# A change to a kernel

A Trainium2 kernel in raw Bass. Each change is traced through the code before it is run; then its result is given, and at the end why.

## The inputs

From the reference program:

~~~python
kernel_name = 'mk_adj_preln_d4_adj_r2_7f5823'
~~~

The reference program's inputs, by name, type and shape:

~~~text
x: float32 [4096, 128]
adj: float32 [4096, 4096]
L0_gnn_weight: float32 [128, 128]
L0_gnn_bias: float32 [128]
L1_gnn_beta: float32 [1]
L2_gnn_W: float32 [128, 128]
L2_gnn_b: float32 [128]
L3_gnn_kernels: float32 [2, 128, 64]
L3_gnn_att_kernels: float32 [2, 128]
~~~

## The kernel

This version passes the check below. Parts that the changes do not touch are left out, as marked.

~~~python
from contextlib import ExitStack
import concourse.bass as bass
from concourse import mybir
P = 128
F = 128
N = 4096
T = N // P
HEADS = 2
FH = F // HEADS
NB = 512
J = N // NB
GRID = P // HEADS
LN_EPS = 1e-5
COS_EPS = 1e-7
F32_MIN = -3.4028234663852886e38
ALU = mybir.AluOpType
ACT = mybir.ActivationFunctionType
F32 = mybir.dt.float32
BF16 = mybir.dt.bfloat16
FP8 = mybir.dt.float8e4
I32 = mybir.dt.int32
U8 = mybir.dt.uint8
AX_X = mybir.AxisListType.X
RMAX = bass.bass_isa.ReduceOp.max
class Tally:
    def __init__(self, sem):
        self.sem, self.n = sem, 0
    def up(self, ins):
        ins.then_inc(self.sem, 1)
        self.n = self.n + 1
        return ins
    def wait(self, eng):
        eng.wait_ge(self.sem, self.n)
class looped:
    def __init__(self, eng, count, *tallies):
        self.eng, self.count, self.tallies = eng, count, tallies
    def __enter__(self):
        self.cm = self.eng.Fori(0, self.count)
        i = self.cm.__enter__()
        self.base = [t.n for t, _ in self.tallies]
        for (t, per), b in zip(self.tallies, self.base):
            t.n = i * per + b
        return i
    def __exit__(self, *exc):
        r = self.cm.__exit__(*exc)
        for (t, per), b in zip(self.tallies, self.base):
            t.n = b + self.count * per
        return r
def build(nc, x, adj_t, w0, b0, beta, w2t, b2, k3, att, out):
    with ExitStack() as ctx:
        def sb(name, shape, dt):
            return ctx.enter_context(nc.sbuf_tensor(name, shape, dt))
        sems = {}
        def sem(name):
            if name not in sems:
                sems[name] = ctx.enter_context(nc.semaphore(name))
            return sems[name]
        table = nc.dram_tensor("v_table", (N, F), F32).ap()
        deg_dram = nc.dram_tensor("deg_rows", (N,), F32).ap()
        adj8 = sb("adj8", [P, T, N], FP8)
        ONE8 = 56.0
        adj_u8 = adj8[:].bitcast(U8)
        arena = sb("arena", [P, 73984 // 4], F32)
        def view(at, nbytes, dt):
            v = arena[:, at // 4:(at + nbytes) // 4]
            return v if dt == F32 else v.bitcast(dt)
        SPLIT_W = 3 * F + 2
        x0 = view(0, 16384, F32).rearrange("p (i f) -> p i f", f=F)
        ht0 = view(24704, 16384, F32)
        gs = view(0, 24704, BF16).rearrange("p (t c) -> p t c", c=SPLIT_W)
        ring0 = view(41088, 8192, F32).rearrange("p (b c) -> p b c", c=NB)
        STAGES, TQ, NQ = 4, 4, 256
        stage = view(49408, 16384, F32).rearrange("p (s t n) -> p s t n", s=STAGES, n=NQ)
        vring = view(24704, 1024, F32).rearrange("p (b f) -> p b f", b=2)
        xr = view(0, 16384, F32).rearrange("p (i f) -> p i f", f=F)
        ht = view(16384, 16384, F32)
        tp = view(32768, 16384, F32).rearrange("p (t f) -> p t f", f=F)
        dt_ = view(32768, 16384, F32)
        hp = view(32768, 16640, F32).rearrange("p (t c) -> p t c", c=130)
        gs2 = view(32768, 24704, BF16).rearrange("p (t c) -> p t c", c=SPLIT_W)
        vt = view(49408, 16384, F32)
        norm_bc = view(49408, 16384, F32)
        work = view(65792, 8192, F32).rearrange("p (b c) -> p b c", c=NB)
        junk = view(65792, 8192, BF16)[:, 0:2048]
        over_j = sb("over_j", [P, NB], BF16)[:]
        ind = view(49408, 4096, FP8).rearrange("p (t k) -> p t k", k=P)
        rows = view(53504, 12288, F32).rearrange("p (r h n) -> p r h n", r=3, n=NB)
        ident = sb("ident", [P, P], F32)
        ident_bf = sb("ident_bf", [P, P], BF16)
# ... lines 90 to 95 left out
        small = sb("small", [P, 512], F32)
# ... lines 97 to 99 left out
        degs = small[:, 288:320]
        degp = small[:, 320:352]
        none = small[:, 352:384]
        normp = small[:, 384:416]
        misc = small[:, 416:512]
        eps_col = misc[:, 0:1]
        beta_col = misc[:, 1:2]
        nbeta = misc[:, 2:3]
# ... lines 108 to 114 left out
        rinv2 = misc[:, 21:25]
        s_col = misc[:, 25:27]
        tneigh = sb("tneigh", [P, T * HEADS], F32)[:].rearrange("p (t h) -> p t h", h=HEADS)
        column = sb("column", [P, 2, T], BF16)
        grid = sb("grid", [P, GRID], F32)
        over_raw = view(53504, 4096, U8)
        over = view(49408, 4096, U8)
# ... lines 122 to 125 left out
        ps = ctx.enter_context(nc.psum_tensor("ps", [P, 8, NB], F32))
        x_rows = x.rearrange("(i q) f -> q i f", q=P)
        out_rows = out.rearrange("(i q) f -> q i f", q=P)
        adj_spread = adj_t.rearrange("(p t) n -> p t n", p=P)
        def spread(a, t, k=1):
            v = a.rearrange("f (p t) -> f t p", t=T)
            if isinstance(t, int) and k == 1:
                return v[:, t, :]
            return v[:, bass.ds(t, k), :].rearrange("f o p -> f (o p)")
        QB = N // NQ
        QT = T // TQ
        HB = 4 * NB
        block = ctx.enter_context(nc.Block())
        def wait_reg(eng, s, value):
            eng.wait_ge(s, value)
            eng.sem_inc(sem("waits_passed"), 1)
        def tile(a, i):
            return a[:, bass.ds(i, 1), :].rearrange("p o f -> p (o f)")
        def col(a, i):
            return a[:, bass.ds(i, 1)]
        def blk(a, j, w=NB):
            return a[:, bass.ds(j * w, w)]
        @block.sync
        def _(sp):
            sp.dma_start(x0, x_rows).then_inc(sem("x0_in"), 16)
            for dst, src in ((w0s[:], w0), (w2s[:], w2t),
                             (k3s[:, 0:F].rearrange("p (h f) -> p h f", h=HEADS), k3.rearrange("h d f -> d h f")),
                             (b0s[:], b0.partition_broadcast(P)), (b2s[:], b2.partition_broadcast(P)),
                             (beta_col, beta.partition_broadcast(P))):
                sp.dma_start(dst, src).then_inc(sem("w_in"), 16)
            with sp.Fori(0, QB) as b:
                for q in range(QT):
                    sp.wait_ge(sem("cast"), b * QT + q + 1)
                    sp.dma_start(stage[:, q % STAGES], adj_spread[:, q * TQ:(q + 1) * TQ, bass.ds(b * NQ, NQ)]
                                 ).then_inc(sem(f"adj_in{q % STAGES}"), 16)
            sp.wait_ge(sem("agg0"), T)
            sp.dma_start(xr, x_rows).then_inc(sem("xr_in"), 16)
            sp.wait_ge(sem("agg0_used"), 2 + T)
            with nc.allow_non_contiguous_dma(reason="one word per node, once"):
                sp.dma_start(deg_dram.rearrange("(i q) -> q i", q=P), degs).then_inc(sem("deg_out"), 16)
            sp.wait_ge(sem("deg_out"), 16)
            sp.dma_start(degp, deg_dram.rearrange("(p t) -> p t", p=P)).then_inc(sem("deg_in"), 16)
            for u in range(2):
                sp.wait_ge(sem(f"v_stored{u}"), 16 * (T // 2))
            sp.dma_start(tp, table.rearrange("(p t) f -> p t f", p=P)).then_inc(sem("tp_in"), 16)
            sp.wait_ge(sem("x2"), 1)
            sp.dma_start(work[:, 0, 0:HEADS * F], att.rearrange("h f -> (h f)").partition_broadcast(P)
                         ).then_inc(sem("att_in"), 16)
            sp.wait_ge(sem("x3"), 1)
            sp.dma_start(out_rows, xr).then_inc(sem("out_stored"), 16)
            sp.wait_ge(sem("out_stored"), 16)
        def dve_front(dve, c, tag, src, ring):
            c.wait(dve)
            for i in range(T):
                c.up(nc.vector.bn_stats(stats[:, i, :], src[:, i, :]))
            c.wait(dve)
            for i in range(T):
                c.up(nc.vector.bn_aggr(mv[:, i, :], stats[:, i, :]))
            c.wait(dve)
            nc.vector.memset(eps_col, LN_EPS).then_inc(sem("var" + tag), 1)
            dve.wait_ge(sem("std" + tag), 1)
            c.up(nc.vector.reciprocal(rstd, rstd))
            c.wait(dve)
            with dve.Fori(0, J // 2) as g2:
                for u in range(2):
                    dve.wait_ge(sem("yt" + tag), g2 * 2 + u + 1)
                    for k in range(4):
                        i = g2 * 8 + u * 4 + k
                        ins = nc.vector.tensor_scalar(ring[:, u, k * F:(k + 1) * F], tile(src, i),
                                                      tile(mv, i)[:, 0:1], col(rstd, i), ALU.subtract, ALU.mult)
                    ins.then_inc(sem("y" + tag), 1)
        def pe_front(pe, tag, ring):
            pe.sem_inc(sem("yt" + tag), 2)
            with pe.Fori(0, J // 2) as g2:
                for u in range(2):
                    pe.wait_ge(sem("y" + tag), g2 * 2 + u + 1)
                    pe.wait_ge(sem("ht" + tag), g2 * 2 + u + 1)
                    for k in range(4):
                        ins = nc.tensor.transpose(ps[:, u, k * F:(k + 1) * F], ring[:, u, k * F:(k + 1) * F], ident[:])
                    ins.then_inc(sem("yt" + tag), 1)
        def act_front(act, tag, dst):
            act.sem_inc(sem("ht" + tag), 2)
            act.wait_ge(sem("var" + tag), 1)
            nc.scalar.activation(rstd, mv[:, :, 1], ACT.Sqrt, bias=eps_col).then_inc(sem("std" + tag), 1)
            with act.Fori(0, J // 2) as g2:
                for u in range(2):
                    act.wait_ge(sem("yt" + tag), g2 * 2 + u + 3)
                    nc.scalar.activation(blk(dst, g2 * 2 + u), ps[:, u, :], ACT.Relu).then_inc(sem("ht" + tag), 1)
        def pe_features(pe, tag, h, w):
            pe.wait_ge(sem("ht" + tag), 2 + J)
            for g2 in range(J // 2):
                for u in range(2):
                    pe.wait_ge(sem("g_read" + tag), g2 * 2 + u + 1)
                    for k in range(4):
                        ins = nc.tensor.matmul(ps[:, 2 + u, k * F:(k + 1) * F], spread(h, g2 * 8 + u * 4 + k), w,
                                               start=True, stop=True)
                    ins.then_inc(sem("g" + tag), 1)
        def act_features(act, tag, ring, dst):
            with act.Fori(0, J // 2) as g2:
                for u in range(2):
                    act.wait_ge(sem("g_read" + tag), g2 * 2 + u + 3)
                    nc.scalar.activation(dst[:, bass.ds(g2 * 8 + u * 4, 4), 0:F],
                                         ring[:, u].rearrange("p (k f) -> p k f", f=F), ACT.Copy
                                         ).then_inc(sem("part1" + tag), 1)
        def dve_features(dve, c, tag, ring, dst, scale):
# ... lines 231 to 253 left out
            nc.vector.memset(zero_col, 0.0).then_inc(sem("split" + tag), 1)
        def pe_aggregate(pe, i, u, tag, src, width, credit_wait):
            pe.wait_ge(sem("agg" + tag + "_used"), credit_wait)
            for t in range(T):
                ins = nc.tensor.matmul(ps[:, u, 0:width], adj8[:, t, i * P:(i + 1) * P], src[:, t, 0:width],
                                       start=(t == 0), stop=(t == T - 1))
            ins.then_inc(sem("agg" + tag), 1)
        @block.gpsimd
        def _(pool):
            nc.gpsimd.memset(ident[:], 0.0).then_inc(sem("id0"), 1)
            nc.gpsimd.memset(ones[:], 1.0).then_inc(sem("id0"), 1)
            nc.gpsimd.iota(grid[:], [[1, GRID]], base=0, channel_multiplier=0,
                           allow_small_or_imprecise_dtypes=True).then_inc(sem("id0"), 1)
            pool.wait_ge(sem("id0"), 3)
            nc.gpsimd.affine_select(out=ident[:], in_=ident[:], compare_op=ALU.not_equal, fill=1.0, base=0,
                                    pattern=[[-1, P]], channel_multiplier=1).then_inc(sem("ident"), 1)
            with pool.Fori(0, T // 2) as b:
                for u in range(2):
                    pool.wait_ge(sem("v"), b * 2 + u + 1)
                    pool.dma_start(table[bass.ds((b * 2 + u) * P, P), :], vring[:, u, :]
                                   ).then_inc(sem(f"v_stored{u}"), 16)
            pool.wait_ge(sem("norm_bc"), J)
            pool.wait_ge(sem("normp"), 1)
            for j in range(J):
                for t in range(T):
                    pool.wait_ge(sem("pv1"), j * T + t + 1)
                    nc.gpsimd.tensor_scalar(work[:, t % 4, :], norm_bc[:, j * NB:(j + 1) * NB], normp[:, t:t + 1], COS_EPS,
                                            ALU.mult, ALU.add).then_inc(sem("den1"), 1)
            pool.wait_ge(sem("trange"), 1)
            nc.gpsimd.partition_all_reduce(trange[:, 4:8], trange[:, 0:4], P, RMAX).then_inc(sem("trange_all"), 1)
        @block.scalar
        def _(act):
# ... lines 286 to 294 left out
            with act.Fori(0, J // 2) as g2:
                for u in range(2):
                    act.wait_ge(sem("vt_ps"), g2 * 2 + u + 1)
                    nc.scalar.activation(blk(vt, g2 * 2 + u), ps[:, u, :], ACT.Copy).then_inc(sem("vt"), 1)
            act.sem_inc(sem("column"), 2)
            with act.Fori(0, N // 2) as n2:
                for p2 in range(2):
                    act.wait_ge(sem("row_max"), n2 * 2 + p2 + 1)
                    nc.scalar.activation(column[:, p2, :], adj_u8[:, :, bass.ds(n2 * 2 + p2, 1)].rearrange("p t o -> p (t o)"),
                                         ACT.Copy, scale=1.0 / ONE8).then_inc(sem("column"), 1)
            act_front(act, "1", ht)
            act.sem_inc(sem("hp"), 2)
# ... lines 307 to 312 left out
            act.wait_ge(sem("sumsq"), 1)
            nc.scalar.activation(normp, normp, ACT.Sqrt).then_inc(sem("normp"), 1)
            act.sem_inc(sem("sumsq_bc"), 2)
            with act.Fori(0, J // 2) as g2:
                for u in range(2):
                    act.wait_ge(sem("sumsq_bc"), g2 * 2 + u + 1)
                    nc.scalar.activation(work[:, u, :], blk(ht, g2 * 2 + u), ACT.Square).then_inc(sem("sq"), 1)
                    act.wait_ge(sem("sumsq_bc"), g2 * 2 + u + 3)
                    nc.scalar.activation(blk(norm_bc, g2 * 2 + u), ps[:, u, :], ACT.Sqrt).then_inc(sem("norm_bc"), 1)
            nc.scalar.preload_act_table(ACT.Exp)
            act.wait_ge(sem("beta"), 1)
            with act.Fori(0, J) as j:
                with act.Fori(0, T // 4) as tt:
                    for u in range(4):
                        act.wait_ge(sem("cos1"), j * T + tt * 4 + u + 5)
                        nc.scalar.activation(work[:, u, :], work[:, u, :], ACT.Exp, bias=nbeta, scale=beta_col
                                             ).then_inc(sem("exp1"), 1)
            act_front(act, "2", ht)
            act.wait_ge(sem("deg1"), 1)
            nc.scalar.activation(degs, degs, ACT.Sqrt).then_inc(sem("deg_sqrt"), 1)
            nc.scalar.activation(degp, degp, ACT.Sqrt).then_inc(sem("deg_sqrt"), 1)
            act_features(act, "2", work, gs2)
            act_front(act, "3", ht)
# ... lines 336 to 348 left out
            with act.Fori(0, J) as j:
# ... lines 350 to 358 left out
                with act.Fori(0, T // 2) as tt:
                    for u in range(2):
                        g = j * T + tt * 2 + u
                        act.wait_ge(sem("pv3"), g + 1)
                        for h in range(HEADS):
                            nc.scalar.activation(work[:, 2 * u + h, :], rows[:, 0, h, :], ACT.Exp,
                                                 bias=tile(tneigh, tt * 2 + u)[:, h:h + 1]).then_inc(sem("ez3"), 1)
                    for u in range(2):
                        for h in range(HEADS):
                            act.wait_ge(sem("score3"), j * (T * 2) + tt * 4 + u * 2 + h + 1)
                            nc.scalar.activation(work[:, 2 * u + h, :], work[:, 2 * u + h, :], ACT.Exp
                                                 ).then_inc(sem("exp3"), 1)
        @block.tensor
        def _(pe):
            pe.wait_ge(sem("ident"), 1)
            pe_front(pe, "0", ring0)
            pe.wait_ge(sem("w_in"), 16 * 6)
            pe_features(pe, "0", ht0, w0s[:])
            pe.wait_ge(sem("split0"), 1)
            for b in range(QB):
                pe.wait_ge(sem("cast"), b * QT + STAGES + QT)
                for u in range(2):
                    pe_aggregate(pe, b * 2 + u, u, "0", gs, 3 * F + 1, b * 2 + u + 1)
            pe.wait_ge(sem("tp_in"), 16)
            pe.wait_ge(sem("agg0_used"), 2 + T)
            for g2 in range(J // 2):
# ... lines 385 to 387 left out
                        ins = nc.tensor.transpose(ps[:, u, k * P:(k + 1) * P], tile(tp, g2 * 8 + u * 4 + k), ident[:])
                    ins.then_inc(sem("vt_ps"), 1)
            pe.wait_ge(sem("vt"), 2 + J)
            with pe.Fori(0, N // 2) as n2:
              for p2 in range(2):
                n = n2 * 2 + p2
                for half in range(2):
                    if half == 0:
                        pe.wait_ge(sem("column"), n + 3)
                    pe.wait_ge(sem("mask_used"), n * 2 + half + 1)
                    for t in range(T // 2):
                        tt = half * (T // 2) + t
                        ins = nc.tensor.matmul(ps[:, 4 * half + t // 4, (t % 4) * P:(t % 4 + 1) * P],
                                               column[:, p2, tt:tt + 1].to_broadcast([P, P]), ident_bf[:],
                                               start=True, stop=True)
                    ins.then_inc(sem("mask"), 1)
            pe.wait_ge(sem("pooled"), 1)
            for g2 in range(J // 2):
                for u in range(2):
                    pe.wait_ge(sem("x0"), g2 * 2 + u + 1)
                    for k in range(4):
                        ins = nc.tensor.transpose(ps[:, u, k * P:(k + 1) * P], blk(dt_, g2 * 8 + u * 4 + k, P), ident[:])
# ... lines 410 to 420 left out
                    pe.wait_ge(sem("sq"), g2 * 2 + u + 1)
                    nc.tensor.matmul(ps[:, u, :], ones[:], work[:, u, :], start=True, stop=True
                                     ).then_inc(sem("sumsq_bc"), 1)
            pe.wait_ge(sem("norm_bc"), J)
            pe.wait_ge(sem("hp"), 2 + J)
            pe.sem_inc(sem("pv1"), 4)
            def dots(j, t, u, g):
                pe.wait_ge(sem("cos1"), g + 1)
                nc.tensor.matmul(ps[:, u, :], spread(ht, t), blk(ht, j), start=True, stop=True).then_inc(sem("dot1"), 1)
            def weigh(t, u, g, first, last):
                pe.wait_ge(sem("prob1"), g + 1)
                for s in range(4):
                    ins = nc.tensor.matmul(ps[:, 4 + s, 0:F + 1], work[:, u, s * P:(s + 1) * P], tile(hp, t)[:, 0:F + 1],
                                           start=first, stop=last)
                ins.then_inc(sem("pv1"), 1)
            def block1(j, last_block):
                pe.wait_ge(sem("x1b"), j + 1)
                for t in range(T):
                    weigh(t, t % 4, j * T + t, t == 0, t == T - 1)
                    if t + 4 < T:
                        dots(j, t + 4, t % 4, j * T + t + 4)
                    elif not last_block:
                        dots(j + 1, t + 4 - T, t % 4, j * T + t + 4)
# ... lines 444 to 472 left out
                ins.then_inc(sem("cnt"), 1)
            pe.wait_ge(sem("over"), 1)
            pe.sem_inc(sem("pv3"), 2)
            with pe.Fori(0, J) as j:
# ... lines 477 to 479 left out
                pe.wait_ge(sem("over_j"), j + 1)
                for h in range(HEADS):
                    nc.tensor.matmul(ps[:, 3 * (1 - h), :], head_ones[:, h, :], over_j, start=True, stop=True
                                     ).then_inc(sem("steps"), 1)
                def weigh3(tt, first, last):
                    for u in range(2):
                        pe.wait_ge(sem("prob3"), j * (T * 2) + tt * 4 + u * 2 + 2)
                        for s in range(4):
                            for h in range(HEADS):
                                ins = nc.tensor.matmul(ps[:, 4 + s, h * (FH + 1):(h + 1) * (FH + 1)],
                                                       work[:, 2 * u + h, s * P:(s + 1) * P],
                                                       cp[:, bass.ds(tt * 2 + u, 1), h, :].rearrange("p o f -> p (o f)"),
                                                       start=(first and u == 0 and h == 0),
                                                       stop=(last and u == 1 and h == 1), skip_group_check=True)
                        ins.then_inc(sem("pv3"), 1)
# ... lines 495 to 499 left out
        def _(dve):
            c = Tally(sem("dve_chain"))
            c.up(nc.vector.memset(zero_col, 0.0))
            dve.wait_ge(sem("ident"), 1)
            c.up(nc.vector.tensor_copy(ident_bf[:], ident[:]))
            dve.wait_ge(sem("x0_in"), 16)
# ... lines 506 to 509 left out
            def activate0(b, stored):
                for u in range(2):
                    i = b * 2 + u
                    dve.wait_ge(sem("agg0"), i + 1)
                    if stored is not None:
                        dve.wait_ge(sem(f"v_stored{u}"), stored)
                    c.up(nc.vector.tensor_reduce(vring[:, u, :], ps[:, u, 0:3 * F].rearrange("p (s f) -> p f s", s=3),
                                                 AX_X, ALU.add))
                    nc.vector.tensor_copy(col(degs, i), ps[:, u, 3 * F:3 * F + 1]).then_inc(sem("agg0_used"), 1)
                    c.wait(dve)
                    c.up(nc.vector.tensor_tensor(vring[:, u, :], vring[:, u, :], b0s[:], ALU.add))
                    c.wait(dve)
                    nc.vector.tensor_scalar(vring[:, u, :], vring[:, u, :], 0.0, None, ALU.max).then_inc(sem("v"), 1)
            activate0(0, None)
            with looped(dve, T // 2 - 1, (c, 4)) as b:
                activate0(b + 1, b * 16 + 16)
            dve.wait_ge(sem("agg0_used"), 2 + T)
            c.up(nc.vector.tensor_scalar(none, degs, 0.0, F32_MIN, ALU.is_equal, ALU.mult))
            dve.wait_ge(sem("vt"), 2 + J)
            dve.sem_inc(sem("mask_used"), 2)
            dve.sem_inc(sem("row_max"), 2)
            with dve.Fori(0, N) as n:
                for half in range(2):
                    if half:
                        dve.wait_ge(sem("mask_used"), n * 2 + half + 2)
                    wait_reg(dve, sem("mask"), n * 2 + half + 1)
                    nc.vector.tensor_tensor_reduce(junk, vt[:, half * HB:(half + 1) * HB],
                                                   ps[:, 4 * half:4 * half + 4, :].rearrange("p b n -> p (b n)"), 1.0,
                                                   rowmax if half else 0.0, ALU.mult, ALU.max,
                                                   rowmax2 if half else rowmax).then_inc(sem("mask_used"), 1)
                dve.wait_ge(sem("mask_used"), n * 2 + 4)
                nc.vector.tensor_copy(col(dt_, n), rowmax2).then_inc(sem("row_max"), 1)
            dve.wait_ge(sem("row_max"), 2 + N)
            nc.vector.memset(zero_col, 0.0).then_inc(sem("pooled"), 1)
            dve.wait_ge(sem("xr_in"), 16)
            dve.sem_inc(sem("x0"), 2)
            with dve.Fori(0, J // 2) as g2:
                for u in range(2):
                    dve.wait_ge(sem("pooled_ps"), g2 * 2 + u + 1)
                    for k in range(4):
                        i = g2 * 8 + u * 4 + k
                        ins = nc.vector.scalar_tensor_tensor(tile(xr, i), ps[:, u, k * P:(k + 1) * P], col(none, i),
                                                             tile(xr, i), ALU.add, ALU.add)
                    ins.then_inc(sem("x0"), 1)
            dve.wait_ge(sem("x0"), 2 + J)
            dve_front(dve, c, "1", xr, work)
            dve.wait_ge(sem("hp"), 2 + J)
            c.up(nc.vector.memset(hp[:, :, F], 1.0))
# ... lines 558 to 563 left out
            c.up(nc.vector.tensor_scalar(nbeta, beta_col, -1.0, None, ALU.mult))
            c.wait(dve)
            nc.vector.tensor_tensor(nbeta, nbeta, beta_col, ALU.min).then_inc(sem("beta"), 1)
            dve.sem_inc(sem("cos1"), 4)
            dve.sem_inc(sem("x1b"), 1)
            with looped(dve, J, (c, T + 1)) as j:
                with looped(dve, T // 4, (c, 4)) as tt:
                    def cosines(u):
                        g = j * T + tt * 4 + u
                        w = work[:, u, :]
                        dve.wait_ge(sem("den1"), g + 1)
                        c.up(nc.vector.reciprocal(w, w))
                        dve.wait_ge(sem("dot1"), g + 1)
                        c.wait(dve)
                        nc.vector.tensor_tensor(w, w, ps[:, u, :], ALU.mult).then_inc(sem("cos1"), 1)
                    def masked(u):
                        w = work[:, u, :]
                        dve.wait_ge(sem("exp1"), j * T + tt * 4 + u + 1)
                        nc.vector.tensor_tensor(w, w, adj_u8[:, bass.ds(tt * 4 + u, 1), bass.ds(j * NB, NB)].rearrange(
                            "p o n -> p (o n)"), ALU.mult).then_inc(sem("prob1"), 1)
                    cosines(0)
                    cosines(1)
# ... lines 586 to 671 left out
                dve.wait_ge(sem("cnt"), j + 1)
# ... lines 673 to 678 left out
                nc.vector.tensor_copy(over_j, blk(over, j)).then_inc(sem("over_j"), 1)
# ... lines 680 to 730 left out
def kernel(**inputs):
# ... lines 732 to 748 left out
    args = [nc.dram_tensor(n, a.shape, _mybir.dt.from_np(a.dtype), kind="ExternalInput").ap()
            for n, a in arrays.items()]
    out = nc.dram_tensor("out_0", (4096, 128), _mybir.dt.float32, kind="ExternalOutput").ap()
# ... lines 752 to 755 left out
~~~

## The check

Each version is built for the chip and then run in the instruction-level simulator with its race detector on. The run must end, and the outputs must be finite and agree with the reference within bounds. A version can fail by a data race, a semaphore race, a deadlock, NaN or inf, wrong values, a read of memory that it has not written, or a refusal by the build. The simulator fills memory that was never written with NaN and refuses most reads of bytes that still belong to an earlier tile. The race detector takes semaphore waits and drains, with what follows from them, as order. Queue order serves between TensorE's matmuls and transposes, except in the row-tile case below; on another engine it does not order a compute instruction's write after an earlier compute instruction's read, whatever the distance. It also counts as data races, when nothing orders them, two engines on one PSUM bank and 32-partition quadrant, reads included; two matmuls from different row tiles of one tiling mode into one bank and quadrant; and two Pool instructions in which different Q7 cores both read or both write the same 16 partitions, the cores being counted from each operand's start partition. A wait on an engine's compute instruction covers its earlier compute instructions. Most reads of SBUF or PSUM bytes last written under another tensor's name are refused, padding included.

## Change 1, to the kernel above

~~~diff
--- before.py
+++ after.py
@@ -10,8 +10,14 @@
 NB = 512
 J = N // NB
 GRID = P // HEADS
+CHUNK = 4
+CHUNKS = T // CHUNK
+KEEP = 32
+KEY0 = 134 * P
+GATHERS = 4
 LN_EPS = 1e-5
 COS_EPS = 1e-7
+TINY = 1e-18
 F32_MIN = -3.4028234663852886e38
 ALU = mybir.AluOpType
 ACT = mybir.ActivationFunctionType
@@ -19,9 +25,11 @@
 BF16 = mybir.dt.bfloat16
 FP8 = mybir.dt.float8e4
 I32 = mybir.dt.int32
+U32 = mybir.dt.uint32
 U8 = mybir.dt.uint8
 AX_X = mybir.AxisListType.X
 RMAX = bass.bass_isa.ReduceOp.max
+RADD = bass.bass_isa.ReduceOp.add
 class Tally:
     def __init__(self, sem):
         self.sem, self.n = sem, 0
@@ -55,7 +63,8 @@
             if name not in sems:
                 sems[name] = ctx.enter_context(nc.semaphore(name))
             return sems[name]
-        table = nc.dram_tensor("v_table", (N, F), F32).ap()
+        list_dram = nc.dram_tensor("dense_rows", (2 * N, 1), I32).ap()
+        table = nc.dram_tensor("v_table", (N + 1, F), F32).ap()
         deg_dram = nc.dram_tensor("deg_rows", (N,), F32).ap()
         adj8 = sb("adj8", [P, T, N], FP8)
         ONE8 = 56.0
@@ -71,6 +80,23 @@
         ring0 = view(41088, 8192, F32).rearrange("p (b c) -> p b c", c=NB)
         STAGES, TQ, NQ = 4, 4, 256
         stage = view(49408, 16384, F32).rearrange("p (s t n) -> p s t n", s=STAGES, n=NQ)
+        key_diag = view(41088, 8192, BF16).rearrange("p (t k) -> p t k", k=P)
+        slots = view(65792, 512, F32).rearrange("p (b k) -> p b k", b=2)
+        keys = view(25728, 4096, F32).rearrange("p (i k) -> p i k", k=KEEP)
+        tmp = [view(b, 4096, I32) for b in (0, 4096)]
+        tri = view(8192, 512, F32)
+        flag = view(8704, 128, F32)
+        cnt = view(8832, 128, F32)
+        seen = view(8960, 128, F32)
+        pos = view(9088, 128, I32)
+        posf = view(9216, 128, F32)
+        ids = view(9344, 128, I32)
+        scan = view(9472, 512, F32).rearrange("p (b w i) -> p b w i", b=2, w=2)
+        tile_max = view(9984, 256, F32).rearrange("p (w i) -> p w i", w=2)
+        rows_list = view(0, 16384, I32)[0:1, :]
+        pooled = view(16384, 16384, F32).rearrange("p (i f) -> p i f", f=F)
+        index = view(65792, 4096, I32).rearrange("p (i k) -> p i k", k=KEEP)
+        gathered = view(69888, 2048, F32).rearrange("p (s f) -> p s f", f=F)
         vring = view(24704, 1024, F32).rearrange("p (b f) -> p b f", b=2)
         xr = view(0, 16384, F32).rearrange("p (i f) -> p i f", f=F)
         ht = view(16384, 16384, F32)
@@ -79,10 +105,9 @@
         hp = view(32768, 16640, F32).rearrange("p (t c) -> p t c", c=130)
         gs2 = view(32768, 24704, BF16).rearrange("p (t c) -> p t c", c=SPLIT_W)
         vt = view(49408, 16384, F32)
-        norm_bc = view(49408, 16384, F32)
+        inv_bc = view(49408, 16384, F32)
         work = view(65792, 8192, F32).rearrange("p (b c) -> p b c", c=NB)
-        junk = view(65792, 8192, BF16)[:, 0:2048]
-        over_j = sb("over_j", [P, NB], BF16)[:]
+        junk = view(71936, 2048, U8)
         ind = view(49408, 4096, FP8).rearrange("p (t k) -> p t k", k=P)
         rows = view(53504, 12288, F32).rearrange("p (r h n) -> p r h n", r=3, n=NB)
         ident = sb("ident", [P, P], F32)
@@ -101,6 +126,7 @@
         degp = small[:, 320:352]
         none = small[:, 352:384]
         normp = small[:, 384:416]
+        neg_eps_inv = normp
         misc = small[:, 416:512]
         eps_col = misc[:, 0:1]
         beta_col = misc[:, 1:2]
@@ -115,7 +141,12 @@
         rinv2 = misc[:, 21:25]
         s_col = misc[:, 25:27]
         tneigh = sb("tneigh", [P, T * HEADS], F32)[:].rearrange("p (t h) -> p t h", h=HEADS)
-        column = sb("column", [P, 2, T], BF16)
+        control = sb("control", [P, 4, T], I32)
+        index_now = sb("index_now", [P, GATHERS], I32)[:]
+        best = view(66304, 128, F32)
+        key_col = misc[:, 28:29]
+        column = view(49152, 64, BF16)
+        over_j = small[:, 0:256].bitcast(BF16)
         grid = sb("grid", [P, GRID], F32)
         over_raw = view(53504, 4096, U8)
         over = view(49408, 4096, U8)
@@ -158,8 +189,6 @@
                     sp.wait_ge(sem("cast"), b * QT + q + 1)
                     sp.dma_start(stage[:, q % STAGES], adj_spread[:, q * TQ:(q + 1) * TQ, bass.ds(b * NQ, NQ)]
                                  ).then_inc(sem(f"adj_in{q % STAGES}"), 16)
-            sp.wait_ge(sem("agg0"), T)
-            sp.dma_start(xr, x_rows).then_inc(sem("xr_in"), 16)
             sp.wait_ge(sem("agg0_used"), 2 + T)
             with nc.allow_non_contiguous_dma(reason="one word per node, once"):
                 sp.dma_start(deg_dram.rearrange("(i q) -> q i", q=P), degs).then_inc(sem("deg_out"), 16)
@@ -167,7 +196,12 @@
             sp.dma_start(degp, deg_dram.rearrange("(p t) -> p t", p=P)).then_inc(sem("deg_in"), 16)
             for u in range(2):
                 sp.wait_ge(sem(f"v_stored{u}"), 16 * (T // 2))
-            sp.dma_start(tp, table.rearrange("(p t) f -> p t f", p=P)).then_inc(sem("tp_in"), 16)
+            sp.wait_ge(sem("key_ps"), CHUNKS * T)
+            sp.dma_start(tp, table[0:N].rearrange("(p t) f -> p t f", p=P)).then_inc(sem("tp_in"), 16)
+            sp.wait_ge(sem("row_put"), 16 * T)
+            sp.dma_start(rows_list, list_dram[0:N].rearrange("n o -> o n")).then_inc(sem("rows_in"), 16)
+            sp.wait_ge(sem("pooled"), 1)
+            sp.dma_start(xr, x_rows).then_inc(sem("xr_in"), 16)
             sp.wait_ge(sem("x2"), 1)
             sp.dma_start(work[:, 0, 0:HEADS * F], att.rearrange("h f -> (h f)").partition_broadcast(P)
                          ).then_inc(sem("att_in"), 16)
@@ -267,17 +301,58 @@
             pool.wait_ge(sem("id0"), 3)
             nc.gpsimd.affine_select(out=ident[:], in_=ident[:], compare_op=ALU.not_equal, fill=1.0, base=0,
                                     pattern=[[-1, P]], channel_multiplier=1).then_inc(sem("ident"), 1)
+            nc.gpsimd.iota(key_col, [[0, 1]], base=P, channel_multiplier=1,
+                           allow_small_or_imprecise_dtypes=True).then_inc(sem("key_col"), 1)
+            pool.wait_ge(sem("key_col"), 1)
+            pool.wait_ge(sem("ident"), 1)
+            pool.wait_ge(sem("split0"), 1)
+            for t in range(T):
+                ins = nc.gpsimd.tensor_scalar(key_diag[:, t, :], ident[:], key_col, float(2 ** t), ALU.mult, ALU.mult)
+            ins.then_inc(sem("key_diag"), 1)
             with pool.Fori(0, T // 2) as b:
                 for u in range(2):
                     pool.wait_ge(sem("v"), b * 2 + u + 1)
                     pool.dma_start(table[bass.ds((b * 2 + u) * P, P), :], vring[:, u, :]
                                    ).then_inc(sem(f"v_stored{u}"), 16)
-            pool.wait_ge(sem("norm_bc"), J)
-            pool.wait_ge(sem("normp"), 1)
+            pool.wait_ge(sem("agg0"), T)
+            nc.gpsimd.memset(tri, 0.0).then_inc(sem("tri0"), 1)
+            pool.wait_ge(sem("tri0"), 1)
+            pool.dma_start(table[N:N + 1, :], tri[0:1, :]).then_inc(sem("zero_row"), 16)
+            pool.wait_ge(sem("zero_row"), 16)
+            nc.gpsimd.affine_select(out=tri, in_=tri, compare_op=ALU.is_ge, fill=1.0, base=0,
+                                    pattern=[[-1, P]], channel_multiplier=1).then_inc(sem("tri"), 1)
+            nc.gpsimd.iota(ids, [[P, T]], base=0, channel_multiplier=1).then_inc(sem("ids"), 1)
+            pool.wait_ge(sem("flag"), 1)
+            nc.gpsimd.partition_all_reduce(tile_max[:, 0, :], seen, P, RMAX).then_inc(sem("tile_max"), 1)
+            nc.gpsimd.partition_all_reduce(tile_max[:, 1, :], flag, P, RADD).then_inc(sem("tile_max"), 1)
+            pool.wait_ge(sem("ids"), 1)
+            pool.wait_ge(sem("pos"), 1)
+            for i in range(T):
+                pool.indirect_dma_start(list_dram, bass.IndirectOffsetOnAxis(pos[:, i:i + 1].bitcast(U32), 0),
+                                        ids[:, i:i + 1], None).then_inc(sem("row_put"), 16)
+            for u in range(2):
+                pool.wait_ge(sem(f"v_stored{u}"), 16 * (T // 2))
+            with pool.Fori(0, T) as i:
+                turns = pool.value_load(control[0:1, 0, bass.ds(i, 1)], min_val=1, max_val=KEEP // GATHERS)
+                before = pool.value_load(control[0:1, 1, bass.ds(i, 1)], min_val=0, max_val=T * KEEP // GATHERS)
+                with pool.Fori(0, turns) as k:
+                    turn = before + k
+                    for half in range(2):
+                        h = GATHERS // 2
+                        pool.wait_ge(sem("used"), turn * GATHERS + half * h + h)
+                        nc.gpsimd.tensor_copy(index_now[:, half * h:(half + 1) * h],
+                                              index[:, bass.ds(i, 1), bass.ds(k * GATHERS + half * h, h)].rearrange(
+                                                  "p o k -> p (o k)")).then_inc(sem("index_now"), 1)
+                        wait_reg(pool, sem("index_now"), turn * 2 + half + 1)
+                        for s in range(half * h, (half + 1) * h):
+                            pool.indirect_dma_start(gathered[:, s, :], None, table,
+                                                    bass.IndirectOffsetOnAxis(index_now[:, s:s + 1].bitcast(U32), 0)
+                                                    ).then_inc(sem(f"gathered{s}"), 16)
+            pool.wait_ge(sem("unit"), J)
             for j in range(J):
                 for t in range(T):
                     pool.wait_ge(sem("pv1"), j * T + t + 1)
-                    nc.gpsimd.tensor_scalar(work[:, t % 4, :], norm_bc[:, j * NB:(j + 1) * NB], normp[:, t:t + 1], COS_EPS,
+                    nc.gpsimd.tensor_scalar(work[:, t % 4, :], inv_bc[:, j * NB:(j + 1) * NB], neg_eps_inv[:, t:t + 1], 1.0,
                                             ALU.mult, ALU.add).then_inc(sem("den1"), 1)
             pool.wait_ge(sem("trange"), 1)
             nc.gpsimd.partition_all_reduce(trange[:, 4:8], trange[:, 0:4], P, RMAX).then_inc(sem("trange_all"), 1)
@@ -296,11 +371,14 @@
                 for u in range(2):
                     act.wait_ge(sem("vt_ps"), g2 * 2 + u + 1)
                     nc.scalar.activation(blk(vt, g2 * 2 + u), ps[:, u, :], ACT.Copy).then_inc(sem("vt"), 1)
-            act.sem_inc(sem("column"), 2)
-            with act.Fori(0, N // 2) as n2:
-                for p2 in range(2):
-                    act.wait_ge(sem("row_max"), n2 * 2 + p2 + 1)
-                    nc.scalar.activation(column[:, p2, :], adj_u8[:, :, bass.ds(n2 * 2 + p2, 1)].rearrange("p t o -> p (t o)"),
+            act.wait_ge(sem("rows_in"), 16)
+            act.wait_ge(sem("control"), 1)
+            count = act.value_load(control[0:1, 2, T - 1:T], min_val=0, max_val=N)
+            with act.If(count > 0):
+                with act.Fori(0, count) as r:
+                    n = act.value_load(rows_list[:, bass.ds(r, 1)], min_val=0, max_val=N - 1)
+                    act.wait_ge(sem("mask"), r * 2 + 2)
+                    nc.scalar.activation(column[:], adj_u8[:, :, bass.ds(n, 1)].rearrange("p t o -> p (t o)"),
                                          ACT.Copy, scale=1.0 / ONE8).then_inc(sem("column"), 1)
             act_front(act, "1", ht)
             act.sem_inc(sem("hp"), 2)
@@ -318,7 +396,7 @@
                     act.wait_ge(sem("sumsq_bc"), g2 * 2 + u + 1)
                     nc.scalar.activation(work[:, u, :], blk(ht, g2 * 2 + u), ACT.Square).then_inc(sem("sq"), 1)
                     act.wait_ge(sem("sumsq_bc"), g2 * 2 + u + 3)
-                    nc.scalar.activation(blk(norm_bc, g2 * 2 + u), ps[:, u, :], ACT.Sqrt).then_inc(sem("norm_bc"), 1)
+                    nc.scalar.activation(blk(inv_bc, g2 * 2 + u), ps[:, u, :], ACT.Sqrt).then_inc(sem("norm_bc"), 1)
             nc.scalar.preload_act_table(ACT.Exp)
             act.wait_ge(sem("beta"), 1)
             with act.Fori(0, J) as j:
@@ -378,7 +456,21 @@
             for b in range(QB):
                 pe.wait_ge(sem("cast"), b * QT + STAGES + QT)
                 for u in range(2):
-                    pe_aggregate(pe, b * 2 + u, u, "0", gs, 3 * F + 1, b * 2 + u + 1)
+                    i = b * 2 + u
+                    pe_aggregate(pe, i, u, "0", gs, 3 * F + 1, i + 1)
+                    if i == 0:
+                        pe.wait_ge(sem("key_diag"), 1)
+                    for k in range(CHUNKS):
+                        if i * CHUNKS + k >= 4:
+                            pe.wait_ge(sem("ranked"), i * CHUNKS + k - 3)
+                        for t in range(CHUNK):
+                            tt = k * CHUNK + t
+                            ins = nc.tensor.matmul(ps[:, 4 + k % 4, t * P:(t + 1) * P], adj8[:, tt, i * P:(i + 1) * P],
+                                                   key_diag[:, tt, :], start=True, stop=True)
+                        ins.then_inc(sem("key_ps"), 1)
+            pe.wait_ge(sem("tri"), 1)
+            pe.wait_ge(sem("flag"), 1)
+            nc.tensor.matmul(ps[:, 2, 0:T], tri, flag, start=True, stop=True).then_inc(sem("rank"), 1)
             pe.wait_ge(sem("tp_in"), 16)
             pe.wait_ge(sem("agg0_used"), 2 + T)
             for g2 in range(J // 2):
@@ -388,19 +480,21 @@
                         ins = nc.tensor.transpose(ps[:, u, k * P:(k + 1) * P], tile(tp, g2 * 8 + u * 4 + k), ident[:])
                     ins.then_inc(sem("vt_ps"), 1)
             pe.wait_ge(sem("vt"), 2 + J)
-            with pe.Fori(0, N // 2) as n2:
-              for p2 in range(2):
-                n = n2 * 2 + p2
-                for half in range(2):
-                    if half == 0:
-                        pe.wait_ge(sem("column"), n + 3)
-                    pe.wait_ge(sem("mask_used"), n * 2 + half + 1)
-                    for t in range(T // 2):
-                        tt = half * (T // 2) + t
-                        ins = nc.tensor.matmul(ps[:, 4 * half + t // 4, (t % 4) * P:(t % 4 + 1) * P],
-                                               column[:, p2, tt:tt + 1].to_broadcast([P, P]), ident_bf[:],
-                                               start=True, stop=True)
-                    ins.then_inc(sem("mask"), 1)
+            pe.sem_inc(sem("mask"), 2)
+            pe.wait_ge(sem("control"), 1)
+            pe.wait_ge(sem("ranked"), CHUNKS * T)
+            count = pe.value_load(control[0:1, 2, T - 1:T], min_val=0, max_val=N)
+            with pe.If(count > 0):
+                with pe.Fori(0, count) as r:
+                    pe.wait_ge(sem("column"), r + 1)
+                    for half in range(2):
+                        pe.wait_ge(sem("mask_used"), r * 2 + half + 1)
+                        for t in range(T // 2):
+                            tt = half * (T // 2) + t
+                            ins = nc.tensor.matmul(ps[:, 4 * half + t // 4, (t % 4) * P:(t % 4 + 1) * P],
+                                                   column[:, tt:tt + 1].to_broadcast([P, P]), ident_bf[:],
+                                                   start=True, stop=True)
+                        ins.then_inc(sem("mask"), 1)
             pe.wait_ge(sem("pooled"), 1)
             for g2 in range(J // 2):
                 for u in range(2):
@@ -421,7 +515,7 @@
                     pe.wait_ge(sem("sq"), g2 * 2 + u + 1)
                     nc.tensor.matmul(ps[:, u, :], ones[:], work[:, u, :], start=True, stop=True
                                      ).then_inc(sem("sumsq_bc"), 1)
-            pe.wait_ge(sem("norm_bc"), J)
+            pe.wait_ge(sem("unit"), J)
             pe.wait_ge(sem("hp"), 2 + J)
             pe.sem_inc(sem("pv1"), 4)
             def dots(j, t, u, g):
@@ -520,38 +614,132 @@
                     c.up(nc.vector.tensor_tensor(vring[:, u, :], vring[:, u, :], b0s[:], ALU.add))
                     c.wait(dve)
                     nc.vector.tensor_scalar(vring[:, u, :], vring[:, u, :], 0.0, None, ALU.max).then_inc(sem("v"), 1)
+                    for k in range(CHUNKS):
+                        wait_reg(dve, sem("key_ps"), i * CHUNKS + k + 1)
+                        nc.vector.max(slots[:, u, k * 8:(k + 1) * 8], ps[:, 4 + k % 4, :]).then_inc(sem("ranked"), 1)
+                    wait_reg(dve, sem("ranked"), i * CHUNKS + CHUNKS)
+                    for k in range(KEEP // 8):
+                        c.up(nc.vector.max(best[:, k * 8:(k + 1) * 8], slots[:, u, :]))
+                        if k < KEEP // 8 - 1:
+                            wait_reg(dve, c.sem, c.n)
+                            c.up(nc.vector.match_replace(slots[:, u, :], best[:, k * 8:(k + 1) * 8], slots[:, u, :], 0.0))
+                            wait_reg(dve, c.sem, c.n)
+                    c.wait(dve)
+                    c.up(nc.vector.tensor_copy(tile(keys, i), best))
             activate0(0, None)
-            with looped(dve, T // 2 - 1, (c, 4)) as b:
+            with looped(dve, T // 2 - 1, (c, 2 * (2 + 2 * (KEEP // 8)))) as b:
                 activate0(b + 1, b * 16 + 16)
             dve.wait_ge(sem("agg0_used"), 2 + T)
             c.up(nc.vector.tensor_scalar(none, degs, 0.0, F32_MIN, ALU.is_equal, ALU.mult))
+            allk = keys.rearrange("p i k -> p (i k)")
+            f0 = tmp[0].bitcast(F32)
+            c.wait(dve)
+            c.up(nc.vector.tensor_scalar(f0, allk, 0.0, None, ALU.is_gt))
+            c.wait(dve)
+            c.up(nc.vector.tensor_reduce(cnt, f0.rearrange("p (i k) -> p i k", k=KEEP), AX_X, ALU.add))
+            c.wait(dve)
+            c.up(nc.vector.tensor_tensor(flag, cnt, degs, ALU.is_lt))
+            c.wait(dve)
+            c.up(nc.vector.tensor_tensor(seen, cnt, flag, ALU.mult))
+            c.wait(dve)
+            nc.vector.tensor_tensor(seen, cnt, seen, ALU.subtract).then_inc(sem("flag"), 1)
+            flat = index.rearrange("p i k -> p (i k)")
+            c.up(nc.vector.tensor_scalar(flat, allk.bitcast(I32), 16, 7, ALU.logical_shift_right,
+                                         ALU.logical_shift_right))
+            c.up(nc.vector.tensor_scalar(tmp[0], allk.bitcast(I32), 16, P - 1, ALU.logical_shift_right, ALU.bitwise_and))
+            c.wait(dve)
+            c.up(nc.vector.tensor_scalar(tmp[0], tmp[0], float(T), -float(KEY0 // P), ALU.mult, ALU.add))
+            c.wait(dve)
+            c.up(nc.vector.tensor_tensor(flat, flat, tmp[0], ALU.add))
+            c.wait(dve)
+            c.up(nc.vector.tensor_scalar(tmp[1], flat, 0.0, float(N + KEY0 // P), ALU.is_lt, ALU.mult))
+            c.wait(dve)
+            nc.vector.tensor_tensor(flat, flat, tmp[1], ALU.add).then_inc(sem("index"), 1)
+            dve.wait_ge(sem("tile_max"), 2)
+            c.up(nc.vector.tensor_scalar(control[:, 0, :], tile_max[:, 0, :], float(GATHERS - 1), None, ALU.add))
+            c.wait(dve)
+            c.up(nc.vector.tensor_scalar(control[:, 0, :], control[:, 0, :], GATHERS.bit_length() - 1, None,
+                                         ALU.logical_shift_right))
+            c.wait(dve)
+            c.up(nc.vector.tensor_scalar(control[:, 0, :], control[:, 0, :], 1.0, None, ALU.max))
+            c.wait(dve)
+            c.up(nc.vector.tensor_copy(scan[:, 0, 0, :], control[:, 0, :]))
+            c.up(nc.vector.tensor_copy(scan[:, 0, 1, :], tile_max[:, 1, :]))
+            a, step = 0, 1
+            while step < T:
+                c.wait(dve)
+                c.up(nc.vector.tensor_copy(scan[:, 1 - a, :, 0:step], scan[:, a, :, 0:step]))
+                c.up(nc.vector.tensor_tensor(scan[:, 1 - a, :, step:T], scan[:, a, :, step:T], scan[:, a, :, 0:T - step],
+                                             ALU.add))
+                a, step = 1 - a, 2 * step
+            c.wait(dve)
+            c.up(nc.vector.tensor_copy(control[:, 3, :], scan[:, a, 0, :]))
+            c.up(nc.vector.tensor_tensor(control[:, 1, :], scan[:, a, 0, :], control[:, 0, :], ALU.subtract))
+            c.wait(dve)
+            nc.vector.tensor_copy(control[:, 2, :], scan[:, a, 1, :]).then_inc(sem("control"), 1)
+            c.up(nc.vector.tensor_tensor(posf, scan[:, a, 1, :], tile_max[:, 1, :], ALU.subtract))
+            dve.wait_ge(sem("rank"), 1)
+            c.wait(dve)
+            c.up(nc.vector.tensor_tensor(posf, posf, ps[:, 2, 0:T], ALU.add))
+            dve.wait_ge(sem("ids"), 1)
+            c.up(nc.vector.tensor_scalar(cnt, ids, float(N), None, ALU.add))
+            c.wait(dve)
+            c.up(nc.vector.tensor_tensor(posf, posf, cnt, ALU.subtract))
+            c.wait(dve)
+            c.up(nc.vector.tensor_tensor(posf, posf, flag, ALU.mult))
+            c.wait(dve)
+            nc.vector.tensor_tensor(pos, posf, cnt, ALU.add).then_inc(sem("pos"), 1)
+            c.up(nc.vector.memset(pooled, 0.0))
             dve.wait_ge(sem("vt"), 2 + J)
+            c.up(nc.vector.memset(dt_, 0.0))
+            c.wait(dve)
             dve.sem_inc(sem("mask_used"), 2)
-            dve.sem_inc(sem("row_max"), 2)
-            with dve.Fori(0, N) as n:
+            dve.sem_inc(sem("used"), GATHERS)
+            dve.wait_ge(sem("rows_in"), 16)
+            dense = dve.value_load(control[0:1, 2, T - 1:T], min_val=0, max_val=N)
+            every = dve.value_load(control[0:1, 3, T - 1:T], min_val=1, max_val=T * KEEP // GATHERS)
+            def dense_row(r):
+                n = dve.value_load(rows_list[:, bass.ds(r, 1)], min_val=0, max_val=N - 1)
                 for half in range(2):
                     if half:
-                        dve.wait_ge(sem("mask_used"), n * 2 + half + 2)
-                    wait_reg(dve, sem("mask"), n * 2 + half + 1)
+                        dve.wait_ge(sem("mask_used"), r * 2 + 3)
+                    wait_reg(dve, sem("mask"), r * 2 + half + 3)
                     nc.vector.tensor_tensor_reduce(junk, vt[:, half * HB:(half + 1) * HB],
                                                    ps[:, 4 * half:4 * half + 4, :].rearrange("p b n -> p (b n)"), 1.0,
                                                    rowmax if half else 0.0, ALU.mult, ALU.max,
                                                    rowmax2 if half else rowmax).then_inc(sem("mask_used"), 1)
-                dve.wait_ge(sem("mask_used"), n * 2 + 4)
+                dve.wait_ge(sem("mask_used"), r * 2 + 4)
                 nc.vector.tensor_copy(col(dt_, n), rowmax2).then_inc(sem("row_max"), 1)
-            dve.wait_ge(sem("row_max"), 2 + N)
+            with dve.Fori(0, T) as i:
+                turns = dve.value_load(control[0:1, 0, bass.ds(i, 1)], min_val=1, max_val=KEEP // GATHERS)
+                before = dve.value_load(control[0:1, 1, bass.ds(i, 1)], min_val=0, max_val=T * KEEP // GATHERS)
+                with dve.Fori(0, turns) as k:
+                    turn = before + k
+                    for s in range(GATHERS):
+                        dve.wait_ge(sem(f"gathered{s}"), turn * 16 + 16)
+                        dve.wait_ge(sem("used"), turn * GATHERS + GATHERS + s)
+                        nc.vector.tensor_tensor(tile(pooled, i), tile(pooled, i), gathered[:, s, :], ALU.max
+                                                ).then_inc(sem("used"), 1)
+                    with dve.If(turn < dense):
+                        dense_row(turn)
+            with dve.If(dense > every):
+                with dve.Fori(every, dense) as r:
+                    dense_row(r)
             nc.vector.memset(zero_col, 0.0).then_inc(sem("pooled"), 1)
             dve.wait_ge(sem("xr_in"), 16)
             dve.sem_inc(sem("x0"), 2)
             with dve.Fori(0, J // 2) as g2:
                 for u in range(2):
                     dve.wait_ge(sem("pooled_ps"), g2 * 2 + u + 1)
+                    four = pooled[:, bass.ds(g2 * 8 + u * 4, 4), :].rearrange("p k f -> p (k f)")
+                    nc.vector.tensor_tensor(four, four, ps[:, u, :], ALU.max).then_inc(sem("x0"), 1)
+                    dve.wait_ge(sem("x0"), g2 * 2 + u + 3)
                     for k in range(4):
                         i = g2 * 8 + u * 4 + k
-                        ins = nc.vector.scalar_tensor_tensor(tile(xr, i), ps[:, u, k * P:(k + 1) * P], col(none, i),
+                        ins = nc.vector.scalar_tensor_tensor(tile(xr, i), tile(pooled, i), col(none, i),
                                                              tile(xr, i), ALU.add, ALU.add)
-                    ins.then_inc(sem("x0"), 1)
-            dve.wait_ge(sem("x0"), 2 + J)
+                    ins.then_inc(sem("x0_sum"), 1)
+            dve.wait_ge(sem("x0_sum"), J)
             dve_front(dve, c, "1", xr, work)
             dve.wait_ge(sem("hp"), 2 + J)
             c.up(nc.vector.memset(hp[:, :, F], 1.0))
@@ -564,17 +752,29 @@
             c.up(nc.vector.tensor_scalar(nbeta, beta_col, -1.0, None, ALU.mult))
             c.wait(dve)
             nc.vector.tensor_tensor(nbeta, nbeta, beta_col, ALU.min).then_inc(sem("beta"), 1)
+            dve.wait_ge(sem("normp"), 1)
+            c.up(nc.vector.tensor_scalar(normp, normp, TINY, None, ALU.max))
+            c.wait(dve)
+            c.up(nc.vector.reciprocal(normp, normp))
+            c.wait(dve)
+            c.up(nc.vector.tensor_scalar(neg_eps_inv, normp, -COS_EPS, None, ALU.mult))
+            with looped(dve, J, (c, 2)) as j:
+                dve.wait_ge(sem("norm_bc"), j + 1)
+                r = blk(inv_bc, j)
+                c.up(nc.vector.tensor_scalar(r, r, TINY, None, ALU.max))
+                wait_reg(dve, c.sem, c.n)
+                c.up(nc.vector.reciprocal(r, r))
+                c.wait(dve)
+                nc.vector.tensor_tensor(blk(ht, j), blk(ht, j), r, ALU.mult).then_inc(sem("unit"), 1)
             dve.sem_inc(sem("cos1"), 4)
             dve.sem_inc(sem("x1b"), 1)
-            with looped(dve, J, (c, T + 1)) as j:
-                with looped(dve, T // 4, (c, 4)) as tt:
+            with looped(dve, J, (c, 1)) as j:
+                with dve.Fori(0, T // 4) as tt:
                     def cosines(u):
                         g = j * T + tt * 4 + u
                         w = work[:, u, :]
                         dve.wait_ge(sem("den1"), g + 1)
-                        c.up(nc.vector.reciprocal(w, w))
                         dve.wait_ge(sem("dot1"), g + 1)
-                        c.wait(dve)
                         nc.vector.tensor_tensor(w, w, ps[:, u, :], ALU.mult).then_inc(sem("cos1"), 1)
                     def masked(u):
                         w = work[:, u, :]
~~~

### Trace

1. The diff in order.
- Constants CHUNK 4, CHUNKS 8, KEEP 32, KEY0 134*128, GATHERS 4, TINY. `table` gains row N; `list_dram` has 2N rows.
- Arena views: `key_diag`, `slots`, `keys`, `tmp`, `tri`, `flag`, `cnt`, `seen`, `pos`, `scan`, `tile_max`, `rows_list`, `pooled`, `index`, `gathered`, `junk` as U8. `column` and `over_j` are re-homed; `best`, `control` and `index_now` are new.
- SP: the `xr` load moves after `pooled`; `tp` waits for `key_ps`; `rows_list` loads after `row_put`.
- Pool: builds `key_diag`, `tri` and `ids`, reduces, scatters, gathers, and changes its den1 arithmetic.
- ACT and PE: the mask loop runs over the listed rows only; PE adds key matmuls in banks 4-7 and a rank matmul in bank 2.
- DVE: ranking, index arithmetic, scan, `pooled` memset, gather/max loop, `dense_row`, unit scaling.

2. Keys. `key_diag` holds (128+p)*2^t, exact in bf16. Its fp32 bits shifted right by 16 are ((134+t)<<7)|p. Then `flat` = 134+t and `tmp[0]` = p*32-134, so the sum is p*T+t, matching `adj_spread`. A zero key gives -134, and adding N+134 gives N, the zero row. The values are right.

3. Ranking. The eight maxima per chunk fill 64 slots, which matches 512 bytes over b=2. Keys of a row are unique. A chunk that loses a neighbour leaves `cnt < degs`, so the row is flagged.
PE at g = i*8+k waits `ranked` >= g-3, so bank 4+k%4 has been read for g-4. For g=4 that is 1, for g=255 it is 252. This closes.

4. Tally. Each u counts reduce 1, add 1, max 4, match_replace 3, copy 1, which is 10. Two give 20, and the constant `2 * (2 + 2 * (KEEP // 8))` is 20. `best` and `slots` are rewritten only after the next tile's first `c.wait(dve)`, which covers the copy into `keys`. They close too.

5. Low arena. `tmp` (0-8192), `tri` and the rest (8192-10240) lie over `gs`. DVE waits `agg0_used` 2+T and Pool waits `agg0` T, so the aggregates are over. `key_diag` (41088-49280) lies over `ring0`; Pool waits `split0`. The body of dve_features is partly left out. `tp` overwrites `key_diag` after `key_ps` 256.

6. `pos`. `tri[p,j]` is 1 for j>p, so bank 2 holds the exclusive rank. Flagged rows get base+rank; others get N+id, distinct and below 2N. `list_dram[0:N]` is loaded whole though only `count` entries were written; `value_load` reads only r<count. Whether the copy of unwritten int32 words is refused cannot be read from the lines; it remains a possible risk.

7. `rows_list` (0-16384) covers `tmp`, `scan`, `pos`, `ids`. SP waits `row_put` 512. That needs `pos`, which follows every DVE use on the same engine, and `rank` covers the read of `tri`. The region is free.

8. `pooled` is view(16384, 16384), bytes 16384-32768. It covers `vring` (24704-25728) and `keys` (25728-29824). `keys` was last read by the `flat` and `tmp[0]` instructions, which later `c.wait`s cover.
Question: are the DMA reads of `vring` over when `c.up(nc.vector.memset(pooled, 0.0))` writes there? The readers are `pool.dma_start(table[...], vring[:, u, :])`, which increment `v_stored{u}`, 16 stores for each u.
First loop trip on DVE: b=0, stored=16. A middle trip: b=7, stored=128. Last trip: b=14, `stored = 240`, so 15 stores per u have landed. The 16th store of each u, for tiles 30 and 31, is issued after that trip's `v`. DVE waits for `v_stored` 256 nowhere.

9. Other paths from those two stores to the memset:
- DVE waits `tile_max` 2. Pool's reductions follow the DMA issue and `flag`; Pool's own `v_stored` waits come after the scatters.
- DVE waits `rank`. PE waits `tri` and `flag`; `tri` follows Pool's `zero_row` wait, which is another DMA's completion.
- DVE waits `ids`, another Pool instruction after that wait.
- SP waits `v_stored` 256 before `tp_in`, and this reaches DVE through `vt_ps` and `vt`. But `dve.wait_ge(sem("vt"), 2 + J)` stands one line below the memset.
So only `zero_row` could help. The Trainium skill says that two DMAs through the same engine are not ordered for a dependent access, that nothing orders DMAs across the 16 engines, and that the completion semaphore is the ordering available. It also says that a later descriptor's completion on one queue implies the earlier one's read is over, and SWDGE posts from all 16 engines. That makes damage on silicon unlikely, but a detector that goes by semaphore waits has no edge from `v_stored` to the memset.

10. Was that pair ordered before? The old DVE code did not write bytes 24704-25728 there. The next writer was ACT's `ht`, long after `vt` and `tp_in`. The exposure comes with the new memset.

11. `dt_` memset is after `vt`, so PE's transposes of `tp` are over. `column` (49152-49216) starts where `dt_` ends, and `hp` comes later. `index` ends at 69888, `gathered` at 71936, `junk` at 73984; they are disjoint.

12. Dense loop. `mask` starts at 2. ACT waits 2r+2, PE makes 2r+4, DVE waits 2r+3 and 2r+4. For r=0: ACT passes at 2, PE needs `column` 1 and `mask_used` 1 and 2 against the initial 2. For r=1: half 0 needs `mask_used` 3. DVE handles rows 0..every-1 inside turns and `range(every, dense)` after, each once. No cycle.

13. Gathers. `used` starts at 4. At turn 0 Pool waits 2 and 4, at turn 1 6 and 8; the last turn runs alike. DVE waits `gathered{s}` 16*(turn+1), and one gather per s is in flight. `index_now` is rewritten only after `used` shows its gathers over.

14. Residual add. PE waits `x0` g+1 with 2 initial, DVE waits g+3 before reading `pooled`; `x0_sum` J precedes front 1. `xr` is loaded after `pooled`, when all `rows_list` reads are over.

15. Unit scaling. dot*(1-eps*inv*inv) approximates the cosine; a zero norm gives 1e18 factors, product about 1e29, times dot 0, so finite. DVE has waited `hp` 2+J before it rewrites `ht`. The c count is 2 per j.

16. Weighing. The first fault met is step 8: the memset of `pooled` over `vring` beside the last two stores to `table`, missing any `v_stored` 256 edge. It stands on every schedule in terms of semaphore order; the only doubt is whether the detector lets the `zero_row` completion cover earlier DMAs of that queue. The unwritten part of `list_dram` ranks second. A data race is forecast.

Verdict before the run: it fails with a data race (chance of passing: 36 in 100).

### Result

The version read memory that it had not written, or went out of bounds.

~~~text
RuntimeError: Attempt to read data for DRAM tensor dense_rows accessed memory that's partially uninitialized
~~~

## Trying a fix

Step 6 found it: `dense_rows` is `list_dram`, and SP's load into `rows_list` reads all N words, while the scatters fill only `count` of them. A repair can write `list_dram[0:N]` before the scatters; `tri`, still zero at the `zero_row` store, is a ready source.

~~~diff
--- before.py
+++ after.py
@@ -319,5 +319,7 @@
             pool.wait_ge(sem("tri0"), 1)
             pool.dma_start(table[N:N + 1, :], tri[0:1, :]).then_inc(sem("zero_row"), 16)
-            pool.wait_ge(sem("zero_row"), 16)
+            pool.dma_start(list_dram[0:N].rearrange("(p t) o -> p (t o)", p=P), tri[:, 0:T].bitcast(I32)
+                           ).then_inc(sem("zero_row"), 16)
+            pool.wait_ge(sem("zero_row"), 32)
             nc.gpsimd.affine_select(out=tri, in_=tri, compare_op=ALU.is_ge, fill=1.0, base=0,
                                     pattern=[[-1, P]], channel_multiplier=1).then_inc(sem("tri"), 1)
~~~

The new store writes 128*32 = 4096 words, exactly N. Pool waits `zero_row` 32, both stores' increments, before it rewrites `tri` and issues the scatters, so listed rows survive and SP's `row_put` wait covers the zeros too. The load then finds every word written. Remaining risks: step 8's `vring` reads beside the `pooled` memset, ordered only through a later Pool store's completion, and anything in the dense and gather loops that the stopped run had not reached. Chance of passing: 74 in 100.

The patched version passed the check.

The run confirms that the missing writes were the fault and that the check finds no second one behind it; the patched version was not run on a chip. The patch makes the words written, as the check asks, but no result depends on the added zeros: for the outputs it only quiets the check. It costs one more store, which Pool must wait out before `affine_select` and the scatters. Another place is `pos`, which could send unflagged rows to the entries from `count` up.

## Why change 1 failed

The message gives the rule: a DMA may not read DRAM bytes that nothing wrote, even where the copied words go unused. Before the change there was no row list; the mask loop took its row number from the loop counter over all N rows. Only entries below the count are consumed, so by the code a chip would copy stale words and ignore them (not run).

The trace in hindsight. Step 6 reached the exact place but left it as a possible risk, and step 16 ranked it second. The check's own text lists a read of memory never written as a failure. The printed arithmetic of `posf`, `flag` and `cnt` makes the gap certain whenever some row is not flagged.

Step 16 preferred the `pooled` memset over `vring`, from steps 8 and 9. The patched version keeps that memset with no added `v_stored` wait, and it passed, so the forecast race was not reported. Step 9 named the cover and discounted it; its claim that the detector has no edge, and step 16's that the fault stands on every schedule, are false. Pool waits `zero_row` after issuing the last two stores, and DVE waits `rank` and `ids`, which come after that wait. The Trainium skill's DMA page says that SWDGE posts the increment from all 16 engines. Within one queue of one engine, a later packet's write comes after an earlier packet's read, so on each engine the stores have then read `vring`. The warning about dependent DMAs, cited in step 9, concerns a DMA that reads what an earlier one writes; here the stores only read `vring`, and the later write is a DVE memset that stands behind the `zero_row` wait.

To carry over. When a scatter fills a new DRAM list sparsely and a later DMA reads a whole range of it, compare the set of indices written with the range read: an unwritten entry fails this check even if no instruction uses it. Before calling a missing wait for a DMA's read a race, follow later SWDGE completions on the same queue: waiting for the full count of one covers the earlier DMA's reads on every engine. Do not rely on queue order alone for an access to bytes that the earlier DMA writes.
